# A change to a kernel

A Trainium2 kernel in Tile for eight cores. Each change is traced through the code before it is run; then its result is given, and at the end why.

## The inputs

From the reference program:

~~~python
kernel_name = 'mk_macaron_d1_jaxref_r2_626f07'
~~~

The reference program's inputs, by name, type and shape, before any split over the cores:

~~~text
L0_attn_x: bfloat16 [2, 2048, 1024]
L0_attn_w_attn: bfloat16 [3072, 1024]
L0_attn_w_o: bfloat16 [1024, 1024]
L0_ffn_in_gamma: bfloat16 [1024]
L0_ffn_in_beta: bfloat16 [1024]
L0_ffn_agg_w: bfloat16 [1024, 1024]
L0_ffn_agg_b: bfloat16 [1024]
L0_ffn_pn_gamma: bfloat16 [1024]
L0_ffn_pn_beta: bfloat16 [1024]
L0_ffn_d1_w: bfloat16 [1024, 4096]
L0_ffn_d1_b: bfloat16 [4096]
L0_ffn_d2_w: bfloat16 [4096, 1024]
L0_ffn_d2_b: bfloat16 [1024]
L0_ffn_bc_w: bfloat16 [1024, 1024]
L0_ffn_bc_b: bfloat16 [1024]
L0_ffn_gate_w: bfloat16 [1024, 1024]
L0_ffn_gate_b: bfloat16 [1024]
L0_ffn_out_gamma: bfloat16 [1024]
L0_ffn_out_beta: bfloat16 [1024]
~~~

## The kernel

This version passes the check below.

~~~python
from concourse import mybir, bass, libnrt
from concourse.libnrt import PhysicalAddress
import concourse.replica_groups as rg
from concourse.masks import make_identity
bf = mybir.dt.bfloat16
f32 = mybir.dt.float32
i32 = mybir.dt.int32
AF = mybir.ActivationFunctionType
ALU = mybir.AluOpType
AX = mybir.AxisListType
G8 = [list(range(8))]
EIGHT = ("core_a", "core_b", "hbm")
D = 1024
DEP = mybir.DependencyInfo(mybir.DependencyClass.Sync, mybir.DependencyReason.DATA)
RM = 0.78125
MAGIC = 520671183.0
CA = 2.04186918
CC = 1.87373318
def input_shard_spec():
    return {
        "L0_attn_w_o": (("core_a", "core_b"), None),
        "L0_ffn_agg_w": (EIGHT, None),
        "L0_ffn_d1_w": (None, EIGHT),
        "L0_ffn_d1_b": (EIGHT,),
        "L0_ffn_d2_w": (EIGHT, None),
        "L0_ffn_bc_w": (None, EIGHT),
        "L0_ffn_bc_b": (EIGHT,),
    }
class Sim:
    SLOTS = {"mm": 4, "pt": 2, "pc": 2}
    LAT = {"p": 0.2, "a": 0.2, "v": 0.13, "g": 0.25}
    def __init__(self, t0):
        self.cur = {k: t0 for k in "pavg"}
        self.tok, self.q, self.tol = {}, {k: [] for k in "pavg"}, {"p": 0.1, "a": 0.05, "v": 0.04, "g": 0.3}
        self.allocs = {k: [] for k in self.SLOTS}
        self.freed = {}
        self.dma = t0 + 2.0
        self.now = t0
        self.cols, self.warm, self.by = {}, {}, {}
        self.kick = 1.6
    def add(self, q, name, dur, deps, fn, takes=None, frees=None):
        self.q[q].append((name, dur, deps, fn, takes, frees))
    def start(self, q, u):
        name, dur, deps, fn, takes, frees = u
        st = self.cur[q]
        for d in deps:
            if d not in self.tok:
                return None
            st = max(st, self.tok[d] - (0.2 if q == "p" and self.by.get(d) == "p" else 0.0))
        if takes:
            al = self.allocs[takes]
            if len(al) >= self.SLOTS[takes]:
                k = al[-self.SLOTS[takes]]
                if k not in self.freed:
                    return None
                st = max(st, self.freed[k])
        return st
    def clock(self, n):
        if n not in self.warm:
            busy = self.cols.get(n - 1, 0) >= 3060
            self.warm[n] = 0 if not busy else (1 if self.clock(n - 1) == 1.625 else 2)
        return (1.625, 0.8125, 1.0)[self.warm[n]]
    def dur(self, q, u, st):
        if q != "p" or u[1] < 0.2 or u[0].startswith("p") or u[0].startswith("fold"):
            return u[1]
        return u[1] * self.clock(int(st / 3.41333))
    def put(self, q, u, st):
        name, dur, deps, fn, takes, frees = u
        dur = self.dur(q, u, st)
        if q == "p" and u[1] >= 0.2:
            n = int((st + dur / 2) / 3.41333)
            self.cols[n] = self.cols.get(n, 0) + u[1] / 0.000513
        fn()
        self.now = max(self.now, st)
        self.cur[q] = st + dur
        self.tok[name] = st + dur + self.LAT[q]
        self.by[name] = q
        if takes:
            self.allocs[takes].append(name)
        if frees:
            self.freed[frees] = self.tok[name]
    def best(self, lim):
        top = None
        for q in "vapg":
            pick, held = None, 1e9
            for k, u in enumerate(self.q[q]):
                st = self.start(q, u)
                if st is None:
                    continue
                tol = self.tol[q]
                if q == "p" and self.clock(int(st / 3.41333)) > 1.5 and sum(v[1] for v in self.q["p"] if self.start(q, v) is not None) > 1.0:
                    tol = self.kick
                if st + self.dur(q, u, st) > min(lim.get(q, 1e9) + tol, held + 0.25):
                    continue
                if pick is None or st < pick[0] - 0.01:
                    pick = (st, k)
                    held = min(held, st)
                if st <= self.cur[q] + 0.01:
                    break
            if pick and (top is None or pick[0] < top[0]):
                top = (pick[0], q, pick[1])
        return top
    def fill(self, until, lim):
        while True:
            b = self.best(lim)
            if b is None or b[0] >= until:
                return
            st, q, k = b
            self.put(q, self.q[q].pop(k), st)
    def chain(self, items, ready):
        for n, (e, dur, lat, fn, side) in enumerate(items):
            lim, t = {}, ready
            for e2, d2, l2, _, s2 in items[n : n + 60]:
                e2 = "g" if e2 == "x" else e2
                lim.setdefault(e2, t)
                if not s2:
                    t += d2 + l2
            st = max(ready, self.cur["g" if e == "x" else e])
            self.fill(st, lim)
            st = max(ready, self.cur["g" if e == "x" else e])
            self.now = max(self.now, st)
            if e == "x":
                b = max(st + 0.5, self.dma)
                self.dma = b + 0.2
                self.cur["g"] = st + 0.1
                fn()
                ready = b + 0.2 + 0.27
            else:
                fn()
                self.cur[e] = st + dur
                if not side:
                    ready = st + dur + lat
        return ready
    def load(self, name, mb):
        self.dma = max(self.dma, self.now + 1.3) + mb * 3.15
        self.tok[name] = self.dma + 1.5
    def run(self, *names):
        while any((not names or u[0] in names) for q in self.q.values() for u in q):
            b = self.best({})
            assert b is not None, [(u[0], [d for d in u[2] if d not in self.tok]) for q in self.q.values() for u in q]
            st, q, k = b
            self.put(q, self.q[q].pop(k), st)
def _phys(logical, arm):
    return PhysicalAddress.from_phys(
        libnrt.logical_to_physical_core_id(logical, arm.node_id_4), node_id=arm.node_id_4
    )
def kernel(tc, ins, outs):
    nc = tc.nc
    out = outs[0].rearrange("b t d -> (b t) d")
    X = ins["L0_attn_x"]
    X2 = X.rearrange("b t d -> (b t) d")
    WA = ins["L0_attn_w_attn"]
    from contextlib import ExitStack
    with ExitStack() as es:
        sb = es.enter_context(tc.sbuf_pool(name="sb", bufs=1))
        wk = es.enter_context(tc.sbuf_pool(name="wk", bufs=2))
        sm = es.enter_context(tc.sbuf_pool(name="sm", bufs=6))
        pch = es.enter_context(tc.psum_pool(name="pch", bufs=2))
        pmm = es.enter_context(tc.psum_pool(name="pmm", bufs=4))
        ptr = es.enter_context(tc.psum_pool(name="ptr", bufs=2))
        V, S, T, GP = nc.vector, nc.scalar, nc.tensor, nc.gpsimd
        ET = mybir.EngineType
        es.enter_context(tc.manual_schedule(engines={ET.PE, ET.DVE, ET.Activation, ET.Pool}))
        sim = Sim(8.85)
        XL = sb.tile([32, 128], bf, name="XL")
        VR = sb.tile([36, 128], bf, name="VR")
        def vload(eng, dst, k, src, n=8):
            eng.dma_start(out=dst[8 * k : 8 * k + n, :], in_=src.rearrange("(c p) -> c p", p=128))
        vload(nc.sync, XL, 0, X[0, 2047, :])
        vload(nc.scalar, XL, 1, X[1, 2047, :])
        vload(nc.sync, XL, 2, ins["L0_ffn_in_gamma"])
        vload(nc.scalar, XL, 3, ins["L0_ffn_in_beta"])
        vload(nc.gpsimd, VR, 0, ins["L0_ffn_pn_gamma"])
        vload(nc.gpsimd, VR, 1, ins["L0_ffn_pn_beta"])
        vload(nc.scalar, VR, 2, ins["L0_ffn_agg_b"])
        vload(nc.gpsimd, VR, 3, ins["L0_ffn_d2_b"])
        vload(nc.scalar, VR, 4, ins["L0_ffn_d1_b"], 4)
        warm = sb.tile([1, 2], f32, name="warm")
        V.memset(warm[:], 0.0)
        S.activation(warm[:], warm[:], AF.Erf)
        aggw = sb.tile([128, D], bf, name="aggw")
        nc.sync.dma_start(out=aggw[:], in_=ins["L0_ffn_agg_w"][:])
        d1 = sb.tile([128, 8, 512], bf, name="d1")
        D1W = ins["L0_ffn_d1_w"].rearrange("(c p) n -> p c n", p=128)
        nc.sync.dma_start(out=d1[:, 0:4, :], in_=D1W[:, 0:4, :])
        nc.sync.dma_start(out=d1[:, 4:8, :], in_=D1W[:, 4:8, :])
        d2 = sb.tile([128, 4, D], bf, name="d2")
        D2W = ins["L0_ffn_d2_w"].rearrange("(c p) n -> p c n", p=128)
        nc.sync.dma_start(out=d2[:, 0:2, :], in_=D2W[:, 0:2, :])
        for nm, mb in (("vr", 0.15), ("aggw", 0.25), ("d1a", 0.5), ("d1b", 0.5), ("d2a", 0.5)):
            sim.load(nm, mb)
        x = [sb.tile([128, D], bf, name=f"x{i}") for i in range(4)]
        gw = sb.tile([128, 8, D], bf, name="gw")
        bcw = sb.tile([128, 8, 128], bf, name="bcw")
        wq = sb.tile([128, 8, 256], bf, name="wq")
        wkk = sb.tile([128, 8, 512], bf, name="wkk")
        wv = sb.tile([128, 8, 512], bf, name="wv")
        wo = sb.tile([128, 2, D], bf, name="wo")
        gb = sb.tile([1, D], bf, name="gb")
        bcb = sb.tile([1, 128], bf, name="bcb")
        ogr = sb.tile([1, 2, D], bf, name="ogr")
        WA3 = WA.rearrange("(s c p) n -> p s c n", s=3, p=128)
        GW3 = ins["L0_ffn_gate_w"].rearrange("(c p) n -> p c n", p=128)
        pid = nc.sync.partition_id()
        def ld(name, mb, after, out_, in_):
            d = nc.sync.dma_start(out=out_, in_=in_)
            tc.add_manual_dep(d.ins, after.ins.name, DEP, reason="queue the load behind the exchange")
            sim.load(name, mb)
        def ld_x(i, t):
            ld(f"ldx{t}", 0.25, i, x[t][:], X2[bass.ds(pid * 512 + 128 * t, 128), :])
        def ld_gw(i, q):
            ld(f"ldg{q}", 0.5, i, gw[:, 2 * q : 2 * q + 2, :], GW3[:, 2 * q : 2 * q + 2, :])
        def ld_rows(i):
            ld("ldr", 0.01, i, gb[:], ins["L0_ffn_gate_b"][:].unsqueeze(0))
            ld("ldr", 0.01, i, bcb[:], ins["L0_ffn_bc_b"][:].unsqueeze(0))
            ld("ldr", 0.01, i, ogr[:, 0, :], ins["L0_ffn_out_gamma"][:].unsqueeze(0))
            ld("ldr", 0.01, i, ogr[:, 1, :], ins["L0_ffn_out_beta"][:].unsqueeze(0))
        HOOK = {
            "a": lambda i: [ld_x(i, 3), ld("d2b", 0.5, i, d2[:, 2:4, :], D2W[:, 2:4, :]), ld_gw(i, 0), ld_gw(i, 1), ld_rows(i)],
            0: lambda i: [ld_gw(i, 2), ld_gw(i, 3), ld_x(i, 2), ld_x(i, 1)],
            1: lambda i: [
                ld("ldq", 0.5, i, wq[:], WA3[:, 0, :, bass.ds((pid // 2) * 256, 256)]),
                ld("ldk0", 0.5, i, wkk[:, 0:4, :], WA3[:, 1, 0:4, bass.ds((pid % 2) * 512, 512)]),
                ld("ldk1", 0.5, i, wkk[:, 4:8, :], WA3[:, 1, 4:8, bass.ds((pid % 2) * 512, 512)]),
                ld_x(i, 0),
            ],
            2: lambda i: [
                ld("ldb", 0.45, i, bcw[:], ins["L0_ffn_bc_w"].rearrange("(c p) n -> p c n", p=128)),
                ld("ldo", 0.5, i, wo[:], ins["L0_attn_w_o"].rearrange("(c p) n -> p c n", p=128)),
                ld("ldv0", 0.5, i, wv[:, 0:4, :], WA3[:, 2, 0:4, bass.ds((pid % 2) * 512, 512)]),
            ],
            3: lambda i: [ld("ldv1", 0.5, i, wv[:, 4:8, :], WA3[:, 2, 4:8, bass.ds((pid % 2) * 512, 512)])],
        }
        ident = sb.tile([128, 128], bf, name="ident")
        make_identity(nc, ident[:])
        onesb = sb.tile([128, 128], bf, name="onesb")
        V.memset(onesb[:], RM / 1024)
        ones1 = sb.tile([1, 128], bf, name="ones1")
        V.memset(ones1[:], 1.0)
        e127 = ident[:, 127:128]
        M = sb.tile([128, 2, 128], bf, name="M")
        GP.memset(M[:], 1.0)
        GP.affine_select(
            out=M[:, 0, :], in_=M[:, 0, :], compare_op=ALU.is_ge, fill=0.0, base=0, pattern=[[1, 128]], channel_multiplier=-1
        )
        GP.affine_select(
            out=M[:, 1, :], in_=M[:, 1, :], compare_op=ALU.is_ge, fill=0.0, base=0, pattern=[[-1, 128]], channel_multiplier=1
        )
        FL = sb.tile([128, 8], f32, name="FL")
        V.memset(FL[:], 1.0)
        V.memset(FL[:, 0:1], 0.0)
        V.memset(FL[:, 4:5], 0.0)
        vpid = nc.vector.partition_id()
        fl = sb.tile([128, 1], f32, name="fl")
        V.tensor_copy(fl[:], FL[:, bass.ds(vpid, 1)])
        M0 = sb.tile([128, 128], bf, name="M0")
        def small(n, i, st, eps, deps):
            S1, S2 = SS[:, i, st, 0:2], SS[:, i, st, 2:4]
            t = {}
            r = R[n, i] = sb.tile([128, 2], f32, name=f"r{n}{i}")
            def new(k, w=1):
                t[k] = sm.tile([128, w], f32, name=f"s_{k}")
                return t[k][:]
            ops = [
                lambda: V.tensor_reduce(out=new("sm", 2), in_=SS[:, i, st, :].rearrange("p (a b) -> p a b", b=2), axis=AX.X, op=ALU.add),
                lambda: V.tensor_scalar(out=new("m"), in0=t["sm"][:, 0:1], scalar1=RM / 1024, scalar2=None, op0=ALU.mult),
                lambda: V.tensor_scalar(out=new("e"), in0=t["sm"][:, 1:2], scalar1=-RM * RM / 1024, scalar2=-RM * RM * eps, op0=ALU.mult, op1=ALU.add),
                lambda: V.scalar_tensor_tensor(out=new("v"), in0=t["m"][:], scalar=t["m"][:, 0:1], in1=t["e"][:], op0=ALU.mult, op1=ALU.add),
                lambda: V.tensor_scalar(out=new("y").bitcast(i32), in0=t["v"][:].bitcast(i32), scalar1=-0.5, scalar2=MAGIC, op0=ALU.mult, op1=ALU.add),
                lambda: V.scalar_tensor_tensor(out=new("w"), in0=t["y"][:], scalar=t["y"][:, 0:1], in1=t["v"][:], op0=ALU.mult, op1=ALU.mult),
                lambda: V.scalar_tensor_tensor(out=new("q"), in0=t["w"][:], scalar=CA, in1=t["w"][:], op0=ALU.add, op1=ALU.mult),
                lambda: V.scalar_tensor_tensor(out=r[:, 0:1], in0=t["q"][:], scalar=CC, in1=t["y"][:], op0=ALU.add, op1=ALU.mult),
                lambda: V.scalar_tensor_tensor(out=r[:, 1:2], in0=t["m"][:], scalar=-1.0 / RM, in1=r[:, 0:1], op0=ALU.mult, op1=ALU.mult),
            ]
            for k, f in enumerate(ops):
                nm = f"{n}m{i}" if k == len(ops) - 1 else f"{n}m{i}_{k}"
                sim.add("v", nm, 0.13 if k in (3, 5) else 0.07, deps if k == 0 else [f"{n}m{i}_{k - 1}"], f)
        def bn_small(i):
            t = {}
            r = R["x", i] = sb.tile([128, 2], f32, name=f"rx{i}")
            b6 = sb.tile([128, 2, 6], f32, name=f"bn{i}")
            def new(k, w=1):
                t[k] = sm.tile([128, w], f32, name=f"x_{k}")
                return t[k][:]
            for k in range(2):
                sim.add("v", f"xb{k}{i}", 0.61, [f"ldx{i}"], lambda k=k: V.bn_stats(out=b6[:, k, :], in_=x[i][:, 512 * k : 512 * k + 512]))
            ops = [
                lambda: V.bn_aggr(out=new("mv", 2), in_=b6[:]),
                lambda: V.tensor_scalar(out=new("v"), in0=t["mv"][:, 1:2], scalar1=-RM * RM, scalar2=-RM * RM * 1e-5, op0=ALU.mult, op1=ALU.add),
                lambda: V.tensor_scalar(out=new("y").bitcast(i32), in0=t["v"][:].bitcast(i32), scalar1=-0.5, scalar2=MAGIC, op0=ALU.mult, op1=ALU.add),
                lambda: V.scalar_tensor_tensor(out=new("w"), in0=t["y"][:], scalar=t["y"][:, 0:1], in1=t["v"][:], op0=ALU.mult, op1=ALU.mult),
                lambda: V.scalar_tensor_tensor(out=new("q"), in0=t["w"][:], scalar=CA, in1=t["w"][:], op0=ALU.add, op1=ALU.mult),
                lambda: V.scalar_tensor_tensor(out=r[:, 0:1], in0=t["q"][:], scalar=CC, in1=t["y"][:], op0=ALU.add, op1=ALU.mult),
                lambda: V.scalar_tensor_tensor(out=r[:, 1:2], in0=t["mv"][:, 0:1], scalar=-1.0, in1=r[:, 0:1], op0=ALU.mult, op1=ALU.mult),
            ]
            for k, f in enumerate(ops):
                nm = f"xm{i}" if k == len(ops) - 1 else f"xm{i}_{k}"
                sim.add("v", nm, 0.13 if k in (0, 3) else 0.07, [f"xb0{i}", f"xb1{i}"] if k == 0 else [f"xm{i}_{k - 1}"], f)
        R, PS = {}, {}
        SS = sb.tile([128, 4, 4, 4], f32, name="SS")
        NWARM = 20
        wscr = sb.tile([128, 1], f32, name="wscr")
        junk = sb.tile([128, D], bf, name="junk")
        def normalize(dst, src, r):
            S.activation(dst, src, AF.Identity, bias=r[:, 1:2], scale=r[:, 0:1])
        def send(cc, k, src, dst, rearrange=False):
            if rearrange:
                inc = cc.remote_dma_broadcast_einops(dst, src, remote_sem=cc.sems[k], rearrange="R p S f -> S p R f")
            else:
                inc = cc.remote_dma_broadcast_einops(dst, src, remote_sem=cc.sems[k], repeat="R p f -> S p R f")
            cc.wait_inc(cc.sems[k], inc, acquire=[dst])
        def chain_tiles(ph):
            t = {"a": sb.tile([128, 9, 16], f32, name=f"Ga{ph}"), "b": sb.tile([128, 8, 128], bf, name=f"BC{ph}")}
            for k in range(4):
                t[k] = sb.tile([128, 9, 16], f32, name=f"G{ph}{k}")
            return t
        def touched(t):
            return [t["b"][:]] + [t[k][:, 0:8, :] for k in ("a", 0, 1, 2, 3)]
        def px_t():
            px = PS["px"] = pch.tile([128, 32], bf, name="pc")
            T.transpose(px[:], XL[:], ident[0:32, 0:32])
        def px_c():
            V.tensor_copy(XT[:], PS.pop("px")[:])
        VT = sb.tile([128, 36], f32, name="VT")
        XT = sb.tile([128, 32], f32, name="XT")
        ING, INB = XT[:, 16:24], XT[:, 24:32]
        PNG, PNB, AGB, D2B = [VT[:, 8 * k : 8 * k + 8] for k in range(4)]
        D1B = VT[:, 32:36]
        GO = sb.tile([128, 2], f32, name="GO")
        pgb = sb.tile([128, 8, 2], bf, name="pgb")
        d1s = sb.tile([128, 8, 512], bf, name="d1s")
        B1 = sb.tile([128, 4], f32, name="B1")
        G1n = sb.tile([128, 4], f32, name="G1n")
        def pv_t():
            pv = PS["pv"] = pch.tile([128, 36], bf, name="pc")
            T.transpose(pv[:], VR[:], ident[0:36, 0:36])
        def pv_c():
            V.tensor_copy(VT[:], PS.pop("pv")[:])
        def go():
            V.tensor_scalar(out=GO[:, 0:1], in0=ING[:, bass.ds(vpid, 1)], scalar1=(1.0 + 1e-6) ** -0.5, scalar2=None, op0=ALU.mult)
            V.tensor_copy(GO[:, 1:2], INB[:, bass.ds(vpid, 1)])
        def fold():
            pb = PS["pb"] = pmm.tile([128, 4, 2], f32, name="mm")
            for m in range(4):
                for c in range(8):
                    T.matmul(pb[:, m, :], d1[:, c, 128 * m : 128 * m + 128], pgb[:, c, :], start=c == 0, stop=c == 7)
        def fold_out():
            pb = PS.pop("pb")
            V.tensor_tensor(out=B1[:], in0=pb[:, :, 1], in1=D1B, op=ALU.add)
            V.tensor_scalar(out=G1n[:], in0=pb[:, :, 0], scalar1=-1.0 / RM, scalar2=None, op0=ALU.mult)
        sim.add("v", "pgb", 0.08, ["VT"], lambda: V.tensor_copy(pgb[:].rearrange("p c k -> p k c"), VT[:, 0:16].rearrange("p (k c) -> p k c", k=2)))
        for c in (0, 1, 2, 3, 4, 5, 6, 7):
            if c in (0, 4, 5):
                sim.add("a", f"ds{c}", 0.61, ["VT", "d1a" if c < 4 else "d1b"], lambda c=c: S.activation(d1s[:, c, :], d1[:, c, :], AF.Copy, scale=PNG[:, c : c + 1]))
            else:
                sim.add(
                    "v", f"ds{c}", 0.27, ["VT", "d1a" if c < 4 else "d1b"],
                    lambda c=c: V.tensor_scalar(out=d1s[:, c, :], in0=d1[:, c, :], scalar1=PNG[:, c : c + 1], scalar2=None, op0=ALU.mult),
                )
        sim.add("p", "fold_", 0.85, ["pgb", "d1a", "d1b"], fold, takes="mm")
        sim.add("v", "fold", 0.3, ["fold_"], fold_out, frees="fold_")
        sim.add("v", "M0", 0.2, ["fold"], lambda: V.tensor_scalar(out=M0[:], in0=M[:, 1, :], scalar1=fl[:, 0:1], scalar2=None, op0=ALU.mult))
        def col_bc(v):
            return v.unsqueeze(2).to_broadcast([128, 8, 2])
        def rs_cols(I, st, eps, mid=None):
            def new(k):
                st[k] = sm.tile([128, 2], f32, name=f"c_{k}")
                return st[k][:]
            ps = lambda: st["ps"]
            I("v", 0.07, 0.01, lambda: V.tensor_scalar(out=new("e"), in0=ps()[:, 2:4], scalar1=-RM, scalar2=-RM * RM * eps, op0=ALU.mult, op1=ALU.add))
            I("v", 0.07, 0.13, lambda: V.tensor_copy(new("m"), ps()[:, 0:2]))
            I("v", 0.07, 0.13, lambda: V.tensor_tensor(out=new("mm"), in0=st["m"][:], in1=st["m"][:], op=ALU.mult))
            I("v", 0.07, 0.13, lambda: V.tensor_tensor(out=new("v"), in0=st["mm"][:], in1=st["e"][:], op=ALU.add))
            I("v", 0.07, 0.13, lambda: V.tensor_scalar(out=new("y").bitcast(i32), in0=st["v"][:].bitcast(i32), scalar1=-0.5, scalar2=MAGIC, op0=ALU.mult, op1=ALU.add))
            I("v", 0.07, 0.06 if mid else 0.13, lambda: V.tensor_tensor(out=new("yv"), in0=st["y"][:], in1=st["v"][:], op=ALU.mult))
            if mid is not None:
                I("v", 0.13, 0.0, lambda: mid(0), True)
            I("v", 0.07, 0.06 if mid else 0.13, lambda: V.tensor_tensor(out=new("w"), in0=st["yv"][:], in1=st["y"][:], op=ALU.mult))
            if mid is not None:
                I("v", 0.13, 0.0, lambda: mid(1), True)
            I("v", 0.07, 0.13, lambda: V.scalar_tensor_tensor(out=new("q"), in0=st["w"][:], scalar=CA, in1=st["w"][:], op0=ALU.add, op1=ALU.mult))
            I("v", 0.07, 0.13, lambda: V.scalar_tensor_tensor(out=new("r"), in0=st["q"][:], scalar=CC, in1=st["y"][:], op0=ALU.add, op1=ALU.mult))
        def chain_items(cc, s0, CT_, ph, st, hook):
            items = []
            def I(e, dur, lat, fn, side=False):
                items.append((e, dur, lat, fn, side))
            def th_sq(n):
                TS = st["TS"]
                V.tensor_tensor(out=TS[:, :, 2:4], in0=TS[:, :, 0:2], in1=TS[:, :, 0:2], op=ALU.mult)
            def ts_x():
                TS = st["TS"] = sb.tile([128, 8, 4], bf, name=f"TSx{ph}")
                V.tensor_copy(TS[:, :, 0:2], st["xl"])
            def stats():
                ps = st["ps"] = pch.tile([128, 4], f32, name="pc")
                for c in range(8):
                    T.matmul(ps[:], onesb[:], st["TS"][:, c, :], start=c == 0, stop=c == 7)
            I("v", 0.07, 0.13, ts_x)
            I("v", 0.08, 0.17, lambda: th_sq("x"))
            I("p", 0.25, 0.22, stats)
            if ph == 1:
                I("v", 0.15, 0.0, go, True)
            def xg():
                t = st["xg"] = sm.tile([128, 2], f32, name="c_xg")
                V.scalar_tensor_tensor(
                    out=t[:], in0=st["ps"][:, 0:2], scalar=-1.0 / RM, in1=st["xl"][:, bass.ds(vpid, 1), :].squeeze(1), op0=ALU.mult, op1=ALU.add
                )
            rs_cols(I, st, 1e-11 / (1.0 + 1e-6))
            rs_tail = items[-2:]
            del items[-2:]
            I("v", 0.07, 0.0, xg, True)
            I("v", 0.13, 0.0, lambda: V.tensor_scalar(out=st["xg"][:], in0=st["xg"][:], scalar1=GO[:, 0:1], scalar2=None, op0=ALU.mult), True)
            items.extend(rs_tail)
            def xn():
                t = st["xn"] = sm.tile([128, 2], bf, name="c_xn")
                for b in range(2):
                    V.scalar_tensor_tensor(
                        out=t[:, b : b + 1], in0=st["xg"][:, b : b + 1], scalar=st["r"][:, b : b + 1], in1=GO[:, 1:2], op0=ALU.mult, op1=ALU.add
                    )
            if ph == 1:
                I("p", 0.07, 0.0, pv_t, True)
            I("v", 0.26, 0.17, xn)
            if ph == 1:
                I("v", 0.1, 0.0, lambda: [pv_c(), sim.tok.__setitem__("VT", sim.now + 0.3)], True)
            def agg():
                pD = st["pD"] = pch.tile([128, 8, 2], f32, name="pc")
                for m in range(8):
                    i = T.matmul(pD[:, m, :], aggw[:, 128 * m : 128 * m + 128], st["xn"][:], start=True, stop=True)
                st["gate"] = i
            I("p", 0.25, 0.2, agg)
            agb = lambda: I("v", 0.1, 0.0, lambda: V.tensor_copy(CT_["a"][:, 8, :].rearrange("p (c b) -> p c b", b=2), col_bc(AGB)), True)
            def exchange(k, scale):
                def pd_f():
                    pd = st["pd"] = sb.tile([128, 16], f32, name=f"pd{ph}{k}")
                    V.tensor_scalar(out=pd[:], in0=st["pD"][:].rearrange("p c b -> p (c b)"), scalar1=scale, scalar2=None, op0=ALU.mult)
                I("v", 0.08, 0.0, pd_f)
                I("x", 0.0, 0.95, lambda: [send(cc, s0 + (0 if k == "a" else 1 + k), st["pd"][:], CT_[k][:, 0:8, :]), hook(k, st["gate"])])
                if k == "a":
                    agb()
                    if ph == 1:
                        I("v", 0.0, 0.0, lambda: sim.run("fold", *[f"ds{c}" for c in range(8)]), True)
                def red():
                    st["red"] = CT_[k][:].rearrange("p r (c b) -> p c b r", b=2)
                    TS = st["TS"] = sb.tile([128, 8, 4], bf, name=f"TS{ph}{k}")
                    with nc.allow_low_precision(reason="internal sum is float32; the result feeds a bf16 matmul"):
                        V.tensor_reduce(out=TS[:, :, 0:2], in_=st["red"], axis=AX.X, op=ALU.add)
                I("v", 0.22, 0.13, red)
            exchange("a", 1.0)
            for k in range(4):
                I("v", 0.08, 0.17, lambda: th_sq(k))
                I("p", 0.25, 0.22, stats)
                def P_mm():
                    pP = st["pP"] = pch.tile([128, 4, 2], f32, name="pc")
                    for m in range(4):
                        for c in range(8):
                            T.matmul(pP[:, m, :], d1s[:, c, 128 * m : 128 * m + 128], st["TS"][:, c, 0:2], start=c == 0, stop=c == 7)
                I("p", 0.85, 0.0, P_mm, True)
                def th_f(k=k):
                    th = st["th"] = sb.tile([128, 8, 2], f32, name=f"th{ph}{k}")
                    V.tensor_reduce(out=th[:], in_=st["red"], axis=AX.X, op=ALU.add)
                I("v", 0.22, 0.0, th_f, True)
                def mid(b):
                    if b == 0:
                        st["pc"] = sm.tile([128, 4, 2], f32, name="c_pc")
                    V.scalar_tensor_tensor(
                        out=st["pc"][:, :, b], in0=G1n[:], scalar=st["m"][:, b : b + 1], in1=st["pP"][:, :, b], op0=ALU.mult, op1=ALU.add
                    )
                rs_cols(I, st, 1e-6, mid)
                def hx_f():
                    st["hx"] = sm.tile([128, 4, 2], f32, name="c_hx")
                    for b in range(2):
                        V.scalar_tensor_tensor(
                            out=st["hx"][:, :, b], in0=st["pc"][:, :, b], scalar=st["r"][:, b : b + 1], in1=B1[:], op0=ALU.mult, op1=ALU.add
                        )
                I("v", 0.26, 0.14, hx_f)
                def erf_f():
                    st["er"] = sm.tile([128, 4, 2], f32, name="c_er")
                    S.activation(st["er"][:], st["hx"][:], AF.Erf, scale=0.7071067811865476)
                I("a", 0.1, 0.14, erf_f)
                def gg_f(k=k):
                    st["gg"] = sm.tile([128, 4, 2], bf, name="c_gg")
                    V.scalar_tensor_tensor(out=st["gg"][:], in0=st["er"][:], scalar=1.0, in1=st["hx"][:], op0=ALU.add, op1=ALU.mult)
                I("v", 0.08, 0.16, gg_f)
                def d2_mm():
                    pD = st["pD"] = pch.tile([128, 8, 2], f32, name="pc")
                    for m in range(8):
                        for c in range(4):
                            i = T.matmul(pD[:, m, :], d2[:, c, 128 * m : 128 * m + 128], st["gg"][:, c, :], start=c == 0, stop=c == 3)
                        if m == 5:
                            st["gate"] = i
                I("p", 0.85, 0.2, d2_mm)
                I(
                    "v", 0.09, 0.0,
                    lambda k=k: V.tensor_tensor(
                        out=CT_[k][:, 8, :].rearrange("p (c b) -> p c b", b=2), in0=st["th"][:], in1=col_bc(D2B), op=ALU.add
                    ), True,
                )
                exchange(k, 0.5)
            def bc_mm():
                pB = st["pB"] = pch.tile([128, 2, 128], f32, name="pc")
                for b in range(2):
                    for c in range(8):
                        T.matmul(pB[:, b, :], st["TS"][:, c, b : b + 1].to_broadcast([128, 128]), bcw[:, c, :], start=c == 0, stop=False)
                    T.matmul(pB[:, b, :], ones1[:], bcb[:], start=False, stop=True)
            I("p", 1.2, 0.2, bc_mm)
            def bs():
                Bs = st["Bs"] = sb.tile([128, 8, 128], bf, name=f"Bs{ph}")
                V.tensor_copy(Bs[:, 0:4, :], st["pB"][:, 0:1, :].to_broadcast([128, 4, 128]))
            I("v", 0.6, 0.0, bs)
            I("a", 0.48, 0.0, lambda: S.copy(st["Bs"][:, 4:8, :], st["pB"][:, 1:2, :].to_broadcast([128, 4, 128])), True)
            I("x", 0.0, 1.5, lambda: send(cc, s0 + 5, st["Bs"][:], CT_["b"][:], rearrange=True))
            return items
        ORD = [3, 2, 1, 0]
        OG2 = sb.tile([128, D], bf, name="OG2")
        OB2 = sb.tile([128, D], bf, name="OB2")
        GBB = sb.tile([128, D], bf, name="GBB")
        h = [sb.tile([128, D], bf, name=f"h{i}") for i in range(4)]
        hT = [sb.tile([128, 8, 128], bf, name=f"hT{i}") for i in range(4)]
        g = [sb.tile([128, D], bf, name=f"g{i}") for i in range(4)]
        xp = [sb.tile([128, D], bf, name=f"xp{i}") for i in range(4)]
        As = sb.tile([128, 2, 512], bf, name="As")
        Cs = sb.tile([128, 4, 256], bf, name="Cs")
        woT = sb.tile([128, 8, 256], bf, name="woT")
        AG = sb.tile([128, 8, 1024], bf, name="AG")
        CG = sb.tile([128, 8, 1024], bf, name="CG")
        h1h = sb.tile([128, D], bf, name="h1h")
        h1hT = sb.tile([128, 8, 128], bf, name="h1hT")
        t1, t2 = chain_tiles(1), chain_tiles(2)
        GL = sb.tile([128, 8, 8], f32, name="GL")
        BCv = lambda t: t["b"][:].rearrange("p r f -> p (r f)")
        HS = [slice(0, 512), slice(512, 1024)]
        def pe(name, alloc, mms, per, dur, deps, kind="mm"):
            n = len(mms) // per
            key = f"{name}_0" if n > 1 else name
            for k in range(n):
                def fn(k=k):
                    if k == 0 and alloc:
                        alloc()
                    for m in mms[per * k : per * k + per]:
                        m()
                nm = name if k == n - 1 else f"{name}_{k}"
                sim.add("p", nm, dur, deps if k == 0 else [f"{name}_{k - 1}"], fn, takes=kind if k == 0 else None)
            return key
        def alloc(key, shape, pool=None, dt=f32, name="mm"):
            def f():
                PS[key] = (pool or pmm).tile(shape, dt, name=name)
            return f
        def transpose(name, src, deps, dst):
            key = ("t", name)
            k = pe(
                name, alloc(key, [128, 8, 128], ptr, bf, "pt"),
                [lambda c=c: T.transpose(PS[key][:, c, :], src[:, 128 * c : 128 * c + 128], ident[:]) for c in range(8)], 8, 0.55, deps, "pt",
            )
            sim.add("a", name + "c", 0.91, [name], lambda: S.copy(dst, PS.pop(key)[:]), frees=k)
        def mm(o, l, r, first, last):
            T.matmul(o, l, r, start=first, stop=last)
        def gate(pre, i, deps):
            transpose(f"{pre}tr{i}", h[i], deps, hT[i][:])
            for hh in range(2):
                key = (pre, i, hh)
                mms = [lambda c=c, hh=hh: mm(PS[pre, i, hh][:], hT[i][:, c, :], gw[:, c, HS[hh]], c == 0, c == 7) for c in range(8)]
                k = pe(f"{pre}gt{hh}{i}", alloc(key, [128, 512]), mms, 2, 0.53, [f"{pre}tr{i}c"] + [f"ldg{q}" for q in range(4)])
                sim.add("v", f"{pre}gb{hh}{i}", 0.6, [f"{pre}gt{hh}{i}", "gbc0", "gbc1"],
                        lambda hh=hh, key=key: V.tensor_tensor(out=PS[key][:], in0=PS[key][:], in1=GBB[:, HS[hh]], op=ALU.add))
                sim.add("a", f"{pre}sg{hh}{i}", 0.5, [f"{pre}gb{hh}{i}"], lambda hh=hh, key=key: S.activation(g[i][:, HS[hh]], PS.pop(key)[:], AF.Sigmoid), frees=k)
        def squares(src, i, st):
            S.activation(junk[:], src, AF.Square, accum_out=SS[:, i, st, 2:3])
        def acc(out_, in0, in1, s):
            V.scalar_tensor_tensor(out=out_, in0=in0, scalar=1.0, in1=in1, op0=ALU.mult, op1=ALU.add, accum_out=s)
        def normed(n, i, dst, src):
            r = R[n, i]
            S.activation(dst, src, AF.Identity, bias=r[:, 1:2], scale=r[:, 0:1])
        def finalize(n, i, bc, t, last):
            for hh in range(2):
                s = HS[hh]
                sim.add("v", f"{n}a{hh}{i}", 0.33, [bc, f"{'2' if last else '1'}sg{hh}{i}"],
                        lambda s=s: V.tensor_tensor(out=g[i][:, s], in0=g[i][:, s], in1=BCv(t)[:, s], op=ALU.mult))
                sim.add("v", f"{n}b{hh}{i}", 0.63, [f"{n}a{hh}{i}"], lambda s=s, hh=hh: acc(g[i][:, s], g[i][:, s], h[i][:, s], SS[:, i, 1, hh : hh + 1]))
            sim.add("a", f"{n}q{i}", 1.04, [f"{n}b0{i}", f"{n}b1{i}"], lambda: squares(g[i][:], i, 1))
            small(n, i, 1, 1e-6, [f"{n}q{i}"])
            for hh in range(2):
                s = HS[hh]
                sim.add("a", f"{n}n{hh}{i}", 0.71, [f"{n}m{i}"], lambda s=s: normed(n, i, g[i][:, s], g[i][:, s]))
                sim.add("v", f"{n}z{hh}{i}", 0.33, [f"{n}n{hh}{i}"], lambda s=s: V.tensor_tensor(out=g[i][:, s], in0=g[i][:, s], in1=OG2[:, s], op=ALU.mult))
                if last:
                    sim.add("v", f"{n}x{hh}{i}", 0.33, [f"{n}z{hh}{i}", f"yp{i}"], lambda s=s: V.tensor_tensor(out=x[i][:, s], in0=x[i][:, s], in1=g[i][:, s], op=ALU.add))
                else:
                    sim.add("v", f"{n}x{hh}{i}", 0.63, [f"{n}z{hh}{i}", f"xp{i}"], lambda s=s, hh=hh: acc(xp[i][:, s], g[i][:, s], xp[i][:, s], SS[:, i, 2, hh : hh + 1]))
        yl = sb.tile([128, 8], f32, name="yl")
        def A_blk(c, dm):
            r = 2 * (c // 2) + (dm // 4)
            o = (c % 2) * 512 + (dm % 4) * 128
            return AG[:, r, o : o + 128]
        def C_row(c, oq):
            r = 2 * oq + (c // 4)
            o = (c % 4) * 256
            return CG[:, r, o : o + 256]
        def last_token():
            def py():
                p = PS["py"] = pch.tile([128, 8], f32, name="pc")
                for o in range(8):
                    mm(p[:, o : o + 1], xp[3][:, 128 * o : 128 * o + 128], e127, True, True)
            sim.add("p", "py", 0.25, ["xd03", "xd13"], py)
            sim.add("v", "yl", 0.1, ["py"], lambda: V.tensor_copy(yl[:], PS.pop("py")[:]))
        def ffn1_end(i):
            finalize("o", i, "BC1", t1, False)
            sim.add("a", f"hq{i}", 1.04, [f"ox0{i}", f"ox1{i}"], lambda: squares(xp[i][:], i, 2))
            small("h", i, 2, 1e-5, [f"hq{i}"])
            sim.add("a", f"hn{i}", 1.13, [f"hm{i}"], lambda: normed("h", i, h[i][:], xp[i][:]))
            transpose(f"htr{i}", h[i], [f"hn{i}"], hT[i][:])
        KT = lambda w: (hT[w] if w >= 0 else h1hT)
        KN = lambda w: (h[w] if w >= 0 else h1h)
        W = {w: {} for w in range(4)}
        def put(w, nm, shape):
            W[w][nm] = wk.tile(shape, bf, name=nm)
        def att_a(w):
            for q in range(2):
                key = ("a", w, q)
                mms = [
                    lambda dd=dd, c=c, q=q: mm(PS["a", w, q][:, dd, :], A_blk(c, 4 * q + dd), hT[w][:, c, :], c == 0, c == 7)
                    for dd in range(4) for c in range(8)
                ]
                k = pe(f"ta{q}{w}", alloc(key, [128, 4, 128]), mms, 8, 0.53, ["AGA", f"htr{w}c"] + ([f"sb{w + 2}"] if w < 2 else []))
                sim.add("a", f"tc{q}{w}", 0.5, [f"ta{q}{w}"],
                        lambda q=q, key=key: [put(w, "tT", [128, 8, 128]) if q == 0 else None, S.copy(W[w]["tT"][:, 4 * q : 4 * q + 4, :], PS.pop(key)[:])], frees=k)
        def att_b(w):
            key = ("b", w)
            mms = [
                lambda kk=kk, c=c: mm(PS[key][:, kk, :], KT(w - kk)[:, c, :], W[w]["tT"][:, c, :], c == 0, c == 7)
                for kk in range(2) for c in range(8)
            ]
            k = pe(f"sb{w}", alloc(key, [128, 2, 128]), mms, 8, 0.53, [f"tc0{w}", f"tc1{w}", f"htr{w - 1}c" if w else "hhtrc"])
            def P0():
                put(w, "P", [128, 2, 128])
                V.scalar_tensor_tensor(out=W[w]["P"][:, 0, :], in0=PS[key][:, 0, :], scalar=0.0, in1=M[:, 0, :], op0=ALU.max, op1=ALU.mult)
            def P1():
                V.scalar_tensor_tensor(
                    out=W[w]["P"][:, 1, :], in0=PS.pop(key)[:, 1, :], scalar=0.0, in1=(M[:, 1, :] if w > 0 else M0[:]), op0=ALU.max, op1=ALU.mult
                )
            sim.add("v", f"P0{w}", 0.2, [f"sb{w}"] + ([f"uc1{w + 2}"] if w < 2 else []), P0)
            sim.add("v", f"P1{w}", 0.2, [f"P0{w}"], P1, frees=k)
            sim.add("v", f"pp{w}", 0.15, [f"P1{w}"], lambda: V.tensor_tensor(out=W[w]["P"][:], in0=W[w]["P"][:], in1=W[w]["P"][:], op=ALU.mult))
        def att_c(w):
            for q in range(2):
                key = ("c", w, q)
                mms = [
                    lambda dd=dd, k=k, q=q: mm(
                        PS["c", w, q][:, dd, :], KN(w - k)[:, 128 * (4 * q + dd) : 128 * (4 * q + dd) + 128], W[w]["P"][:, k, :], k == 0, k == 1
                    )
                    for dd in range(4) for k in range(2)
                ]
                k = pe(f"uc{q}{w}", alloc(key, [128, 4, 128]), mms, 8, 0.53, [f"pp{w}"] + ([f"yd1{w + 2}"] if w < 2 else []))
                sim.add("a", f"ut{q}{w}", 0.5, [f"uc{q}{w}"],
                        lambda q=q, key=key: [put(w, "UT", [128, 8, 128]) if q == 0 else None, S.copy(W[w]["UT"][:, 4 * q : 4 * q + 4, :], PS.pop(key)[:])], frees=k)
        def att_d(w):
            for q in range(2):
                key = ("d", w, q)
                mms = [
                    lambda qq=qq, c=c, q=q: mm(PS["d", w, q][:, qq, :], W[w]["UT"][:, c, :], C_row(c, 2 * q + qq), c == 0, c == 7)
                    for qq in range(2) for c in range(8)
                ]
                k = pe(f"yd{q}{w}", alloc(key, [128, 2, 256]), mms, 4, 0.53, ["AGC", f"ut0{w}", f"ut1{w}"])
                sim.add("v", f"xd{q}{w}", 0.63, [f"yd{q}{w}"],
                        lambda q=q, key=key: acc(xp[w][:, HS[q]], PS.pop(key)[:].rearrange("p a n -> p (a n)"), xp[w][:, HS[q]], SS[:, w, 3, q : q + 1]), frees=k)
            sim.add("a", f"yq{w}", 1.04, [f"xd0{w}", f"xd1{w}"], lambda: squares(xp[w][:], w, 3))
            small("y", w, 3, 1e-5, [f"yq{w}"])
            sim.add("a", f"yn{w}", 1.13, [f"ym{w}"] + ([f"uc1{w + 1}"] if w < 3 else ["halo"]), lambda: normed("y", w, h[w][:], xp[w][:]))
            sim.add("v", f"yp{w}", 0.61, [f"xd0{w}", f"xd1{w}", f"ym{w}"], lambda: V.tensor_tensor(out=x[w][:], in0=xp[w][:], in1=OB2[:], op=ALU.add))
        ffn1_end(3)
        ffn1_end(2)
        att_a(3)
        att_b(3)
        att_c(3)
        att_d(3)
        last_token()
        for k in range(2):
            for hh in range(2):
                key = ("og", k, hh)
                kk = pe(f"og{k}{hh}", alloc(key, [128, 512]), [lambda k=k, hh=hh: mm(PS["og", k, hh][:], ones1[:], ogr[:, k, HS[hh]], True, True)], 1, 0.27, ["ldr"])
                sim.add("a", f"ogc{k}{hh}", 0.5, [f"og{k}{hh}"], lambda k=k, hh=hh: S.mul((OG2, OB2)[k][:, HS[hh]], PS.pop(("og", k, hh))[:], 0.5), frees=kk)
        for hh in range(2):
            kk = pe(f"gb{hh}", alloc(("gb", hh), [128, 512]), [lambda hh=hh: mm(PS["gb", hh][:], ones1[:], gb[:, HS[hh]], True, True)], 1, 0.27, ["ldr"])
            sim.add("a", f"gbc{hh}", 0.5, [f"gb{hh}"], lambda hh=hh: S.copy(GBB[:, HS[hh]], PS.pop(("gb", hh))[:]), frees=kk)
        def input_tile(i):
            bn_small(i)
            sim.add("a", f"xn{i}", 1.13, [f"xm{i}"], lambda: normed("x", i, h[i][:], x[i][:]))
            sim.add("g", f"xp{i}", 2.1, [f"ldx{i}", "ogc10", "ogc11"], lambda: GP.tensor_tensor(out=xp[i][:], in0=x[i][:], in1=OB2[:], op=ALU.add))
            gate("1", i, [f"xn{i}"])
        input_tile(3)
        for m in range(2):
            key = ("A", m)
            k = pe(f"A{m}", alloc(key, [128, 512]),
                   [lambda c=c, m=m: mm(PS["A", m][:], wq[:, c, 128 * m : 128 * m + 128], wkk[:, c, :], c == 0, c == 7) for c in range(8)],
                   2, 0.53, ["ldq", "ldk0", "ldk1"])
            sim.add("a", f"Ac{m}", 0.5, [f"A{m}"], lambda m=m: S.mul(As[:, m, :], PS.pop(("A", m))[:], 1.0 / 128), frees=k)
        input_tile(2)
        for oc in range(2):
            transpose(f"wo{oc}", wo[:, oc, :], ["ldo"], woT[:, :, 128 * oc : 128 * oc + 128])
        for m in range(2):
            key = ("C", m)
            mms = [
                lambda c=c, q=q, m=m: mm(PS["C", m][:, q, :], wv[:, c, 128 * (2 * m + q) : 128 * (2 * m + q) + 128], woT[:, c, :], c == 0, c == 7)
                for q in range(2) for c in range(8)
            ]
            k = pe(f"C{m}", alloc(key, [128, 2, 256]), mms, 4, 0.53, ["wo0c", "wo1c", "ldv0", "ldv1"])
            sim.add("a", f"Cc{m}", 0.5, [f"C{m}"], lambda m=m: S.copy(Cs[:, 2 * m : 2 * m + 2, :], PS.pop(("C", m))[:]), frees=k)
        input_tile(1)
        input_tile(0)
        ffn1_end(1)
        ffn1_end(0)
        STAGE = {"a": att_a, "b": att_b, "c": att_c, "d": att_d, "z": lambda w: finalize("z", w, "BC2", t2, True), "g": lambda w: gate("2", w, [f"yn{w}"] + ([f"sb{w + 1}"] if w < 3 else []))}
        for s_ in "a2 b2 c2 d2 g3 z3 a1 b1 c1 d1 g2 z2 a0 t0 b0 c0 d0 g1 z1 g0 z0".split():
            if s_ == "t0":
                transpose("hhtr", h1h, ["halo"], h1hT[:])
            else:
                STAGE[s_[0]](int(s_[1]))
        def warm_mm(k):
            if k == 0:
                PS["warm"] = pmm.tile([128, 512], f32, name="mm")
            T.matmul(PS["warm"][:], d1[:, k % 8, 0:128], d1[:, k % 8, :], start=True, stop=True)
        for k in range(NWARM):
            sim.add("p", f"wu{k}", 0.53 / 2, ["fold"] if k == 0 else [f"wu{k - 1}"], lambda k=k: warm_mm(k), takes="mm" if k == 0 else None)
        sim.add("v", "wuend", 0.07, [f"wu{NWARM - 1}"], lambda: V.tensor_copy(wscr[:], PS.pop("warm")[:, 0:1]), frees="wu0")
        V.memset(SS[:], 0.0)
        with tc.collective(replica_groups=G8, shared_outs=touched(t1) + [AG[:], CG[:]], sems=8) as cc:
            def ag(nm, k, src, dst):
                send(cc, k, src, dst)
                sim.dma = max(sim.dma, sim.now + 0.5) + 5.85
                sim.tok[nm] = sim.dma + 0.5
            sim.add("g", "sendA", 0.1, ["bcs", "Ac0", "Ac1"], lambda: ag("AGA", 6, As[:].rearrange("p a n -> p (a n)"), AG[:]))
            sim.add("g", "sendC", 0.1, ["bcs", "sendA", "Cc0", "Cc1"], lambda: ag("AGC", 7, Cs[:].rearrange("p a n -> p (a n)"), CG[:]))
            st = {"xl": XT[:, 0:16].rearrange("p (b c) -> p c b", b=2)}
            items = [("p", 0.07, 0.2, px_t, False), ("v", 0.1, 0.13, px_c, False)]
            items += chain_items(cc, 0, t1, 1, st, lambda k, i: HOOK[k](i))
            sim.tol.update(p=0.5)
            t = sim.chain(items, 11.4)
            sim.tok["bcs"] = sim.now + 0.2
            sim.tok["BC1"] = t
            sim.run("yl")
        with tc.collective(replica_groups=G8, shared_outs=touched(t2) + [GL[:], h1h[:]], sems=8) as cc:
            send(cc, 0, yl[:], GL[:])
            for arm in tc.SwitchCoreId([ET.Pool], n=128):
                r = arm.logical % 8
                tgt = _phys(arm.logical - r + (r + 1) % 8, arm)
                m = rg.get_dma_mask_from_physical(arm.pa.phys, tgt.phys)
                src = _phys(arm.logical - r + (r + 7) % 8, arm)
                mi = rg.get_dma_mask_from_physical(src.phys, arm.pa.phys)
                cc.remote_dma(h1h[:], h[3][:], remote_sem=cc.sems[7], pid=tgt.pnc, routing_id=tgt.rid, dma_engine_mask=m)
                cc.wait_inc(cc.sems[7], bin(mi).count("1"), acquire=[h1h[:]])
            t = sim.now
            sim.tok["halo"] = t + 4.0
            xl2 = sb.tile([128, 8, 2], f32, name="xl2")
            st = {"xl": xl2[:]}
            items = [("v", 0.1, 0.13, lambda: V.tensor_copy(xl2[:].rearrange("p c b -> p b c"), GL[:, 3:8:4, :]), False)]
            items += chain_items(cc, 1, t2, 2, st, lambda k, i: None)
            sim.tol.update(p=0.6, v=0.1, a=0.1)
            sim.tok["BC2"] = sim.chain(items, t + 1.3)
        RV = {w: nc.dram_tensor(f"RV{w}", [8, 128, D], bf) for w in ORD}
        o4 = out.rearrange("(r t p) d -> t r p d", r=8, t=4)
        with tc.collective(replica_groups=G8, shared_outs=[RV[w][:] for w in ORD], sems=4) as cc:
            def gather(w):
                for arm in tc.SwitchCoreId([ET.Pool], n=128):
                    r = arm.logical % 8
                    tgt = _phys(arm.logical - r, arm)
                    if r:
                        m = rg.get_dma_mask_from_physical(arm.pa.phys, tgt.phys)
                        cc.remote_dma(RV[w][r], x[w][:], remote_sem=cc.sems[w], pid=tgt.pnc, routing_id=tgt.rid, dma_engine_mask=m)
                    else:
                        if w == 3:
                            cc.wait_entry_barrier(synchronizes=[RV[k][:] for k in ORD])
                        else:
                            arrived(arm, w + 1)
            def arrived(arm, w):
                tot = sum(bin(rg.get_dma_mask_from_physical(_phys(arm.logical + k, arm).phys, arm.pa.phys)).count("1") for k in range(1, 8))
                cc.wait_inc(cc.sems[w], tot, acquire=[RV[w][:]])
            for w in ORD:
                sim.add("g", f"gather{w}", 0.2, [f"zx0{w}", f"zx1{w}"] + ([f"gather{w + 1}"] if w < 3 else []), lambda w=w: gather(w))
            sim.run()
            for arm in tc.SwitchCoreId([ET.Pool], n=128):
                if arm.logical % 8 == 0:
                    arrived(arm, 0)
        for arm in tc.SwitchCoreId([ET.SP], n=128):
            if arm.logical % 8 == 0:
                for w in ORD:
                    nc.sync.dma_start(out=o4[w, 0], in_=x[w][:])
                    nc.sync.dma_start(out=o4[w, 1:8], in_=RV[w][1:8])
~~~

## The check

Each version is built for the chip and then run in the instruction-level simulator with its race detector on. The run must end, and the outputs must be finite and agree with the reference within bounds. A version can fail by a data race, a semaphore race, a deadlock, NaN or inf, wrong values, a read of memory that it has not written, or a refusal by the build. The simulator fills memory that was never written with NaN and refuses most reads of bytes that still belong to an earlier tile. Tile gives a tile its slot at its first write; tiles of one tag take their slots in the order in which the code first writes them, while other ready work may be reordered; a deadlock over slots is found when the kernel is built.

## Change 1, to the kernel above

~~~diff
--- before.py
+++ after.py
@@ -40,6 +40,20 @@
         self.kick = 1.6
     def add(self, q, name, dur, deps, fn, takes=None, frees=None):
         self.q[q].append((name, dur, deps, fn, takes, frees))
+    def rank(self, sinks):
+        units = {u[0]: (q, u) for q in self.q for u in self.q[q]}
+        succ = {}
+        for nm, (q, u) in units.items():
+            for d in u[2]:
+                succ.setdefault({"AGA": "sendA", "AGC": "sendC"}.get(d, d), []).append(nm)
+        memo = {}
+        def r(nm):
+            if nm not in memo:
+                q, u = units[nm]
+                memo[nm] = u[1] + max([sinks.get(nm, 0.0)] + [r(x) + (6.5 if nm[:4] == "send" else 0.0 if units[x][0] == q == "p" else self.LAT[q]) for x in succ.get(nm, [])])
+            return memo[nm]
+        for q in self.q:
+            self.q[q].sort(key=lambda u: -r(u[0]))
     def start(self, q, u):
         name, dur, deps, fn, takes, frees = u
         st = self.cur[q]
@@ -580,7 +594,7 @@
             for hh in range(2):
                 s = HS[hh]
                 sim.add("a", f"{n}n{hh}{i}", 0.71, [f"{n}m{i}"], lambda s=s: normed(n, i, g[i][:, s], g[i][:, s]))
-                sim.add("v", f"{n}z{hh}{i}", 0.33, [f"{n}n{hh}{i}"], lambda s=s: V.tensor_tensor(out=g[i][:, s], in0=g[i][:, s], in1=OG2[:, s], op=ALU.mult))
+                sim.add("v", f"{n}z{hh}{i}", 0.33, [f"{n}n{hh}{i}", f"ogc0{hh}"], lambda s=s: V.tensor_tensor(out=g[i][:, s], in0=g[i][:, s], in1=OG2[:, s], op=ALU.mult))
                 if last:
                     sim.add("v", f"{n}x{hh}{i}", 0.33, [f"{n}z{hh}{i}", f"yp{i}"], lambda s=s: V.tensor_tensor(out=x[i][:, s], in0=x[i][:, s], in1=g[i][:, s], op=ALU.add))
                 else:
@@ -620,7 +634,7 @@
                     for dd in range(4) for c in range(8)
                 ]
                 k = pe(f"ta{q}{w}", alloc(key, [128, 4, 128]), mms, 8, 0.53, ["AGA", f"htr{w}c"] + ([f"sb{w + 2}"] if w < 2 else []))
-                sim.add("a", f"tc{q}{w}", 0.5, [f"ta{q}{w}"],
+                sim.add("a", f"tc{q}{w}", 0.5, [f"ta{q}{w}"] + ([f"tc0{w}"] if q else []),
                         lambda q=q, key=key: [put(w, "tT", [128, 8, 128]) if q == 0 else None, S.copy(W[w]["tT"][:, 4 * q : 4 * q + 4, :], PS.pop(key)[:])], frees=k)
         def att_b(w):
             key = ("b", w)
@@ -636,8 +650,8 @@
                 V.scalar_tensor_tensor(
                     out=W[w]["P"][:, 1, :], in0=PS.pop(key)[:, 1, :], scalar=0.0, in1=(M[:, 1, :] if w > 0 else M0[:]), op0=ALU.max, op1=ALU.mult
                 )
-            sim.add("v", f"P0{w}", 0.2, [f"sb{w}"] + ([f"uc1{w + 2}"] if w < 2 else []), P0)
-            sim.add("v", f"P1{w}", 0.2, [f"P0{w}"], P1, frees=k)
+            sim.add("v", f"P0{w}", 0.2, [f"sb{w}"] + ([f"uc0{w + 2}", f"uc1{w + 2}"] if w < 2 else []), P0)
+            sim.add("v", f"P1{w}", 0.2, [f"P0{w}", "M0"], P1, frees=k)
             sim.add("v", f"pp{w}", 0.15, [f"P1{w}"], lambda: V.tensor_tensor(out=W[w]["P"][:], in0=W[w]["P"][:], in1=W[w]["P"][:], op=ALU.mult))
         def att_c(w):
             for q in range(2):
@@ -648,8 +662,8 @@
                     )
                     for dd in range(4) for k in range(2)
                 ]
-                k = pe(f"uc{q}{w}", alloc(key, [128, 4, 128]), mms, 8, 0.53, [f"pp{w}"] + ([f"yd1{w + 2}"] if w < 2 else []))
-                sim.add("a", f"ut{q}{w}", 0.5, [f"uc{q}{w}"],
+                k = pe(f"uc{q}{w}", alloc(key, [128, 4, 128]), mms, 8, 0.53, [f"pp{w}"] + ([f"yd0{w + 2}", f"yd1{w + 2}"] if w < 2 else []))
+                sim.add("a", f"ut{q}{w}", 0.5, [f"uc{q}{w}"] + ([f"ut0{w}"] if q else []),
                         lambda q=q, key=key: [put(w, "UT", [128, 8, 128]) if q == 0 else None, S.copy(W[w]["UT"][:, 4 * q : 4 * q + 4, :], PS.pop(key)[:])], frees=k)
         def att_d(w):
             for q in range(2):
@@ -663,7 +677,7 @@
                         lambda q=q, key=key: acc(xp[w][:, HS[q]], PS.pop(key)[:].rearrange("p a n -> p (a n)"), xp[w][:, HS[q]], SS[:, w, 3, q : q + 1]), frees=k)
             sim.add("a", f"yq{w}", 1.04, [f"xd0{w}", f"xd1{w}"], lambda: squares(xp[w][:], w, 3))
             small("y", w, 3, 1e-5, [f"yq{w}"])
-            sim.add("a", f"yn{w}", 1.13, [f"ym{w}"] + ([f"uc1{w + 1}"] if w < 3 else ["halo"]), lambda: normed("y", w, h[w][:], xp[w][:]))
+            sim.add("a", f"yn{w}", 1.13, [f"ym{w}"] + ([f"uc0{w + 1}", f"uc1{w + 1}"] if w < 3 else ["halo"]), lambda: normed("y", w, h[w][:], xp[w][:]))
             sim.add("v", f"yp{w}", 0.61, [f"xd0{w}", f"xd1{w}", f"ym{w}"], lambda: V.tensor_tensor(out=x[w][:], in0=xp[w][:], in1=OB2[:], op=ALU.add))
         ffn1_end(3)
         ffn1_end(2)
@@ -720,6 +734,10 @@
         for k in range(NWARM):
             sim.add("p", f"wu{k}", 0.53 / 2, ["fold"] if k == 0 else [f"wu{k - 1}"], lambda k=k: warm_mm(k), takes="mm" if k == 0 else None)
         sim.add("v", "wuend", 0.07, [f"wu{NWARM - 1}"], lambda: V.tensor_copy(wscr[:], PS.pop("warm")[:, 0:1]), frees="wu0")
+        SINKS = {"yl": 75.0, "sendA": 6.5, "sendC": 6.5}
+        SINKS.update({f"zx{hh}{w}": 4.0 + 5.8 * (w + 1) for w in ORD for hh in range(2)})
+        SINKS.update({f"ds{c}": 100.0 for c in range(8)})
+        SINKS["fold"] = 100.0
         V.memset(SS[:], 0.0)
         with tc.collective(replica_groups=G8, shared_outs=touched(t1) + [AG[:], CG[:]], sems=8) as cc:
             def ag(nm, k, src, dst):
@@ -732,6 +750,7 @@
             items = [("p", 0.07, 0.2, px_t, False), ("v", 0.1, 0.13, px_c, False)]
             items += chain_items(cc, 0, t1, 1, st, lambda k, i: HOOK[k](i))
             sim.tol.update(p=0.5)
+            sim.rank(SINKS)
             t = sim.chain(items, 11.4)
             sim.tok["bcs"] = sim.now + 0.2
             sim.tok["BC1"] = t
~~~

### Trace

1. Hunks in order.
 - `Sim.rank` sorts each of the four unit lists by the longest remaining path.
 - `{n}z` gains the dep `ogc0{hh}` (OG2).
 - `tc1` gains `tc0` (tag `tT`).
 - `P0{w}` waits on both `uc` of w+2 (tag `P`). `P1` gains `M0`.
 - `uc` waits on both `yd` of w+2, and `ut1` on `ut0` (tag `UT`).
 - `yn{w}` waits on both `uc` of w+1 (h[w]).
 - `SINKS` is a new dict, and `sim.rank(SINKS)` runs before the first chain.
 No shape, semaphore or tile size changes; only the emission order does.

2. Does `rank` itself run? `units` is built before any sort, and `r` reads `units` and `succ`, not the list being sorted. `q` inside `r` is local. Every value in `succ` is a unit name. Gather units are added later, so they are absent here. AGA and AGC map to sendA and sendC, and no send depends on a `ta` or `yd`, so no cycle arises. Depth: input about 17, finalize 15, h stage 13, attention about 19, y stage 11, gate 8, finalize 15, so about 100, and a little over with crossings such as yd3 to uc1. Even at two frames per level this stays far below Python's usual limit of 1000.

3. Emission order is program order for dependency tracking, so a read emitted before its write would take old or unwritten bytes. A unit is emitted only when `if d not in self.tok: return None` lets it through. Every pair once ordered only by list position must now be ordered by names.

4. OG2: written by `ogc0{hh}`, read by `{n}z`. Previously only queue position ordered them; now the dep does. OB2: `xp{i}` lists "ogc10", "ogc11", and `yp` lies behind `xd`, behind `ox`, behind `xp`. GBB: `{pre}gb` lists gbc0 and gbc1. M0: `P1` lists it.

5. `wk` tiles: `put(w, "tT", ...)` happens in `tc0`, so `tc1` running first would raise a KeyError or write a stale tile. `[f"tc0{w}"] if q` closes this, and `ut0` does the same for UT. `P1` depends on `P0`. `sb` lists both tc units and `yd` both ut units, so readers see whole tiles.

6. Could a third tile of a `wk` tag (bufs=2) be asked for while its slot's old tile still has readers to be emitted? For w=1: tT1 comes after ta1, after sb3, which was tT3's last reader; P1's tile comes after uc03 and uc13; UT1 comes after yd03 and yd13. For w=0 the same holds against w=2. The order could also vary. Tile 3 ranks first (yl carries 75), and 2 ranks above 1 through `4.0 + 5.8 * (w + 1)` (21.4 against 15.6). Order 3,2,0,1 is harmless: 0 takes tile 3's slot, whose readers precede, and 1 takes tile 2's, whose readers tile 0 has already waited for. Order 3,1,2,0 is unlikely: ta1 waits for sb3, which waits for htr2c, so ta2 has its operands by then and a higher rank.

7. h[i] and hT[i]. `xn` writes h, read by 1tr and `ob`. `hn` rewrites h behind hm, hq, both ox, and so both b and both sg, hence both gt chains. `yn{w}` rewrites h[w], read by uc{w} and by uc{w+1} with k=1. With only `uc1{w+1}` named, a sorted list could emit uc0 later; now both are named. Its own uc lies behind yd. For w=3, "halo" is set after `cc.remote_dma(h1h[:], h[3][:]...)` is emitted. `2tr{w}c` rewrites hT[w]: ta{w} and sb{w} precede through yn, and sb{w+1} is listed in stage g.

8. g, x, xp and SS. `2sg` rewrites g after yn, hence after hq and both ox, the last readers in round one. `yp` rewrites x after xd, behind ox and xp, so after GP and `xn` read it. `zx` waits for yp. SS column set 1 is used by both o and z: the z accumulators come after 2sg, after om has read. The SS memset is emitted before the chain starts filling.

9. `sm` has 6 slots per tag. Per tile the o, h, y and z chains are strictly sequential, so at most 4 chains share an `s_` tag, and `x_` has at most 4. This holds under any sort.

10. Can the sort wedge the `mm` ring of 4 so that `assert b is not None` fires? The suspicion is gt against gb: 1gt03 holds its bank until `1sg`, which needs gbc0, while `gb0` itself needs a bank. Four gt chunks before gb0 would block everything. Ranks: gt's first chunk adds 4*0.53 + 0.2 = 2.32 above 1gb03; gb0 adds 0.27+0.2+0.5+0.2 = 1.17, so gt does rank higher. Readiness decides: `ld_rows` is queued in hook "a", whereas gt needs ldg2 and ldg3, queued in hook 0, 1.6 µs of transfer each and at a later exchange. The gb units need one 0.27 slot each in that gap. Also `ld_x(i, 2)` is queued after ldg3, so at first only tile 3's two gt tiles compete, leaving two banks for gb0 and gb1. The ring does not lock.

11. Other `mm` holders: sb1 holds its bank until P1 of tile 1, which needs uc03 and uc13, which need banks. If three other allocations followed sb1 before them, the ring would lock. sb1 needs ta01 and ta11 (eight chunks, over 4 µs) after sb3, plus two copies; uc3 needs three short Vector units after sb3 and carries yl's rank. sb0 against uc2 is similar, and sb0 also waits for halo. The model puts uc first. The warm tile is low rank: if its bank blocks others, the wu units become the only choice and finish. `pt` holders wait only for their own copy.

12. `pc` (2 slots) is taken by `py` with no `takes`, but py needs xd3, which needs BC1, set after chain 1; `sim.run("yl")` then emits it before chain 2. The fold and ds units carry sink 100 and are still forced by `sim.run("fold", ...)` before the d1s and B1 reads in the chain.

13. Pool order: sendA and sendC need "bcs", set after the chain, and yl needs AGC, so both go out inside the first collective. All cores run the same Python, so the order matches across cores. PSUM: each pe tile has its own bank, and chunks chain by name, so accumulation groups in a bank stay sequential.

14. Weighing: the edges that list position used to supply are now named. The riskiest new order is the tag and bank reuse in steps 6 and 11, where a lock would appear at build time; it is closed by `[f"sb{w + 2}"]`, the paired uc and yd deps and the rank gap. The riskiest access is `yn{w}` over h[w], closed by `[f"uc0{w + 1}", f"uc1{w + 1}"]`. The forecast is a pass, with a slot deadlock as the residual risk.

Verdict before the run: it passes the check (chance of passing: 82 in 100).

### Result

The version passed the check.

## Why change 1 passed

A near version read memory that it had not written, or went out of bounds:

~~~text
concourse.bass_interp.WorkerFailure: Worker process crashed during simulation: 1 (exit code 1), 4 (exit code 1), 5 (exit code 1), 6 (exit code 1), 7 (exit code 1), 8 (exit code 1)
Worker 1 raised RuntimeError: Attempt to read data for sbuf tensor OG2_182 (id: 42) accessed memory that's uninitialized
(The other workers' errors are in this exception's `raised`, and on stderr.)
~~~

From that version to this one (the hunks that bear on the fault; 4 others are left out):

~~~diff
--- before.py
+++ after.py
@@ -595,5 +595,5 @@
                 s = HS[hh]
                 sim.add("a", f"{n}n{hh}{i}", 0.71, [f"{n}m{i}"], lambda s=s: normed(n, i, g[i][:, s], g[i][:, s]))
-                sim.add("v", f"{n}z{hh}{i}", 0.33, [f"{n}n{hh}{i}"], lambda s=s: V.tensor_tensor(out=g[i][:, s], in0=g[i][:, s], in1=OG2[:, s], op=ALU.mult))
+                sim.add("v", f"{n}z{hh}{i}", 0.33, [f"{n}n{hh}{i}", f"ogc0{hh}"], lambda s=s: V.tensor_tensor(out=g[i][:, s], in0=g[i][:, s], in1=OG2[:, s], op=ALU.mult))
                 if last:
                     sim.add("v", f"{n}x{hh}{i}", 0.33, [f"{n}z{hh}{i}", f"yp{i}"], lambda s=s: V.tensor_tensor(out=x[i][:, s], in0=x[i][:, s], in1=g[i][:, s], op=ALU.add))
~~~

`sim.rank(SINKS)` reorders all unit lists, so an emission order that only list position supplied must now be a named dep. The rule is in the code: apart from a full bank ring, `start` holds a unit back only for a named dep that is missing (`if d not in self.tok`), and a read emitted ahead of its write has no earlier write to depend on.

OG2 was the weakest place. It is written by `ogc0{hh}` and read only in `{n}z`. In the passing kernel the `og` units stood ahead of `input_tile(3)` in their lists, and no dep named `ogc00` or `ogc01`. In the near version nothing depended on `ogc0{hh}`, so its rank is just its own 0.5, and `og0{hh}` ranks 0.27 + 0.2 + 0.5 = 0.97; both sort low. `oz` depended only on `on`. The message, an uninitialized read of "sbuf tensor OG2_182", names the buffer; only `{n}z` reads it, so the reader is likely the first `oz`, though the unit is not printed.

The added `f"ogc0{hh}"` holds `{n}z` until that half is written, and it also gives `ogc0` a successor, so its rank rises with the path behind it. OB2 and GBB were already named, in `xp{i}` and `{pre}gb`. The other new deps close similar openings in `wk` tiles, M0 and h; no run shown exercises those one at a time.

On a chip. No chip run of this version is shown, and a pass in the simulator leaves that open.

The trace in hindsight. The forecast was right. Step 4 decided it: OG2 had been ordered only by queue position, and the dep now orders it, which is what the near version's message confirms.

One false clause: step 5, "or write a stale tile". Each `W[w]` starts as `{}` and gets `tT` once, in `tc0`, so running `tc1` first could only raise a KeyError.

Three clauses are loose. In step 8, `hq` reads `xp`, so only the two `ox` units are last readers of `g`. In step 10, "Four gt chunks" should be four gt tiles, since `takes=kind if k == 0` gives a bank to the first chunk alone. In step 11, two other allocations after sb1 would already lock the ring of 4, because uc03 and uc13 both need a bank before sb1 is freed.

Unproven rather than closed: step 6's "whose readers precede" (`ta0` names sb2, not sb3), and the bank rings in steps 10 and 11, which rest on ranks and modelled times. The pass settles that no slot deadlock was found in this build's emitted order.

To carry over. When a static emission list is re-sorted by priority, check for every buffer that each reader's dep list names its writer or a unit that itself lies behind that writer, above all constants prepared once whose writer has no listed consumer and therefore sinks in the ranking.
